# A change to a kernel

A Trainium2 kernel in Tile for eight cores. Each change is traced through the code before it is run; then its result is given, and at the end why.

## The inputs

From the reference program:

~~~python
kernel_name = 'mk_recurrent_d1_jaxref_r8_5989d0'
_drawn_inputs = setup_float32
def setup_float32(seed: int=0):
    np.random.seed(seed)
    _w = jnp.asarray
    def _L0_attn_setup():
        import jax, jax.numpy as jnp
        import numpy as np
        import math
        B, S, DM = (1, 256, 512)
        H, HKV, HD = (32, 8, 128)
        EPS = 1e-06
        NEG_INF = -1e+30
        def _alibi_slopes(n_heads: int) -> np.ndarray:
            start = 2 ** (-2 ** (-(math.log2(n_heads) - 3)))
            return np.array([start * start ** i for i in range(n_heads)], dtype=np.float32)
        def _rmsnorm(t, w):
            tf = t.astype(jnp.float32)
            inv = jax.lax.rsqrt(jnp.mean(tf * tf, axis=-1, keepdims=True) + EPS)
            return (tf * inv * w).astype(t.dtype)
        key = jax.random.key(0)
        ks = jax.random.split(key, 5)
        std = 0.02
        return {'x': jax.random.normal(ks[0], (B, S, DM), dtype=jnp.float32), 'Wq': jax.random.normal(ks[1], (H * HD, DM), dtype=jnp.float32) * std, 'Wk': jax.random.normal(ks[2], (HKV * HD, DM), dtype=jnp.float32) * std, 'Wv': jax.random.normal(ks[3], (HKV * HD, DM), dtype=jnp.float32) * std, 'Wo': jax.random.normal(ks[4], (H * HD, DM), dtype=jnp.float32).T * (std / math.sqrt(2 * 32)), 'q_norm_w': jnp.ones((HD,), dtype=jnp.float32), 'k_norm_w': jnp.ones((HD,), dtype=jnp.float32)}
    _L0_attn_in = _L0_attn_setup()
    def _L0_ffn_setup():
        import jax, jax.numpy as jnp
        import numpy as np
        ALPHA = 32
        R = 16
        SCALING = ALPHA / R
        key = jax.random.key(0)
        k1, k2, k3, k4 = jax.random.split(key, 4)
        B_, S, D = (4, 256, 512)
        H, r, O = (8, R, 512)
        x = jax.random.normal(k1, (B_, S, D), dtype=jnp.float32)
        A = jax.random.normal(k2, (H, r, D), dtype=jnp.float32) * 0.02
        Bm = jax.random.normal(k3, (H, O, r), dtype=jnp.float32) * 0.02
        Wr = jax.random.normal(k4, (H, D), dtype=jnp.float32) * 0.02
        br = jnp.zeros((H,), dtype=jnp.float32)
        return {'x': x, 'A': A, 'B': Bm, 'Wr': Wr, 'br': br}
    _L0_ffn_in = _L0_ffn_setup()
    _d = {'L0_attn_x': _L0_attn_in['x'], 'L0_attn_Wq': _L0_attn_in['Wq'], 'L0_attn_Wk': _L0_attn_in['Wk'], 'L0_attn_Wv': _L0_attn_in['Wv'], 'L0_attn_Wo': _L0_attn_in['Wo'], 'L0_attn_q_norm_w': _L0_attn_in['q_norm_w'], 'L0_attn_k_norm_w': _L0_attn_in['k_norm_w'], 'L0_ffn_A': _L0_ffn_in['A'], 'L0_ffn_B': _L0_ffn_in['B'], 'L0_ffn_Wr': _L0_ffn_in['Wr'], 'L0_ffn_br': _L0_ffn_in['br']}
    _x0 = _d['L0_attn_x']
    _d['L0_attn_x'] = jax.random.normal(jax.random.fold_in(jax.random.key(0), 1), (2, 512, 512), dtype=_x0.dtype)
    del _x0
    return _d
def setup_float32(seed=0):
    import zlib
    import numpy as np
    out = dict(_drawn_inputs(seed))
    spreads = {'L0_attn_q_norm_w': (1.0, 0.6), 'L0_attn_k_norm_w': (1.0, 0.6), 'L0_ffn_br': (0.0, 0.8)}
    factors = {'L0_attn_Wq': 8.0,
     'L0_attn_Wk': 8.0,
     'L0_attn_Wv': 8.0,
     'L0_attn_Wo': 8.0,
     'L0_ffn_A': 8.0,
     'L0_ffn_B': 8.0,
     'L0_ffn_Wr': 8.0}
    for name, (base, spread) in spreads.items():
        noise = np.random.default_rng([zlib.crc32(name.encode()), seed]).standard_normal(out[name].shape)
        drawn = base * np.exp(spread * noise) if base else spread * noise
        out[name] = jnp.asarray(drawn.astype(out[name].dtype))
    for name, factor in factors.items():
        out[name] = (out[name] * factor).astype(out[name].dtype)
    return out
def setup_inputs():
    return {k: jnp.asarray(v).astype(jnp.bfloat16) for k, v in setup_float32(0).items()}
~~~

## The kernel

This version passes the check below.

~~~python
import ml_dtypes
import numpy as np
from concourse import mybir
import concourse.bass as bass
from concourse.libnrt import get_dma_mask_from_physical, logical_to_physical_core_id, PhysicalAddress
BF = mybir.dt.bfloat16
F32 = mybir.dt.float32
AF = mybir.ActivationFunctionType
OP = mybir.AluOpType
AX = mybir.AxisListType
ET = mybir.EngineType
SHIFT = 13.0
GUARD = 68.0 ** 2 / 128.0
ROWMAX = float(np.exp(2.5))
P = 128
def input_shard_spec():
    j = ("core_b", "hbm")
    return {
        "L0_attn_x": ("core_a", None, None),
        "L0_attn_Wq": (j, None),
        "L0_attn_Wk": (j, None),
        "L0_attn_Wv": (j, None),
        "L0_attn_Wo": (None, j),
        "L0_ffn_B": (None, j, None),
    }
def _ranks(arm):
    lg = arm.logical
    base = lg - lg % 8
    return lg % 8, [logical_to_physical_core_id(base + r, arm.node_id_4, trn_type="TRN2") for r in range(8)]
def _engines(src, dst, lo, n):
    m = get_dma_mask_from_physical(src, dst)
    e = [k for k in range(16) if m >> k & 1]
    return sum(1 << k for k in e[lo:lo + n])
class _Plan:
    LAG = 0.13
    def __init__(self, banks):
        self.banks = banks
        self.tasks = {}
    def add(self, name, eng, deps=(), fn=None, take=None, give=(), ready=0.0, extra=0.0):
        opts = eng if isinstance(eng, list) else [eng]
        self.tasks[name] = dict(name=name, opts=opts, deps=tuple(deps), fn=fn, take=take, give=give, ready=ready, extra=extra)
    def solve(self):
        T = self.tasks
        users = {n: [] for n in T}
        for n, t in T.items():
            for d in t["deps"]:
                users[d].append(n)
        rank = {}
        def depth(n):
            if n not in rank:
                t = T[n]
                rank[n] = min(c for _, c in t["opts"]) + t["extra"] + self.LAG + max([depth(u) for u in users[n]], default=0.0)
            return rank[n]
        for n in T:
            depth(n)
        givers = {}
        for n, t in T.items():
            for a in t["give"]:
                givers.setdefault(a, set()).add(n)
        slots = {b: [0.0] * k for b, k in self.banks.items()}
        free, end, used, left, order = {}, {}, {}, set(T), []
        while left:
            cand = []
            for n in left:
                t = T[n]
                if any(d not in end for d in t["deps"]):
                    continue
                base = max([end[d] + self.LAG for d in t["deps"]] + [t["ready"]])
                if t["take"]:
                    if not slots[t["take"]]:
                        continue
                    base = max(base, min(slots[t["take"]]) + self.LAG)
                e, c = min(t["opts"], key=lambda o: max(base, free.get(o[0], 0.0)) + o[1])
                cand.append((max(base, free.get(e, 0.0)), -rank[n], n, e, c))
            assert cand, "no task can start: " + " ".join(sorted(left))
            first = min(c[0] for c in cand)
            best = min(cand)
            same = [c for c in cand if c[3] == best[3] and c[0] <= first + 0.03]
            start, _, n, e, c = min(same, key=lambda c: c[1])
            t = T[n]
            if t["take"]:
                sl = slots[t["take"]]
                sl.remove(min(sl))
                used[n] = t["take"]
            free[e] = start + c
            end[n] = start + c + t["extra"]
            for a in t["give"]:
                givers[a].discard(n)
                if not givers[a]:
                    slots[used[a]].append(max(end[m] for m in T if a in T[m]["give"] and m in end))
            order.append((start, len(order), n, e))
            left.discard(n)
        order.sort()
        self.length = max(end.values())
        return [(n, e) for _, _, n, e in order]
    def issue(self):
        for n, e in self.solve():
            if self.tasks[n]["fn"]:
                self.tasks[n]["fn"](e)
def kernel(tc, ins, outs):
    nc = tc.nc
    out = outs[0]
    x, wq, wk, wv, wo = (ins["L0_attn_" + n] for n in ("x", "Wq", "Wk", "Wv", "Wo"))
    fa, fb, wr, br = (ins["L0_ffn_" + n] for n in ("A", "B", "Wr", "br"))
    qw, kw = ins["L0_attn_q_norm_w"], ins["L0_attn_k_norm_w"]
    pos = np.arange(P)
    rel = pos[None, :] - pos[:, None]
    tab_np = np.zeros((4, P, 2, 4, 4, P), np.float32)
    for c in range(4):
        for i in range(8):
            for d in range(4):
                dd = rel + P * d
                tab_np[c, :, i // 4, d, i % 4, :] = np.where(dd >= 0, np.exp(SHIFT - 2.0 ** (-0.25 * (8 * c + i + 1)) * dd), 0.0)
    tab_t = nc.inline_tensor(tab_np.astype(ml_dtypes.bfloat16), name="decay")
    slope_np = np.zeros((4, P, 8), np.float32)
    for c in range(4):
        for i in range(8):
            slope_np[c, :, i] = 2.0 ** (-0.25 * (8 * c + i + 1)) * P ** 0.5
    slope_t = nc.inline_tensor(slope_np, name="slopes")
    with (
        tc.sbuf_pool(name="cst", bufs=1) as cst,
        tc.sbuf_pool(name="wrk", bufs=4) as wrk,
        tc.sbuf_pool(name="wk8", bufs=8) as wk8,
        tc.sbuf_pool(name="wk2", bufs=2) as wk2,
        tc.sbuf_pool(name="wk20", bufs=12) as wk20,
        tc.psum_pool(name="psR", bufs=2) as psR,
        tc.psum_pool(name="psS", bufs=2) as psS,
        tc.psum_pool(name="psT", bufs=2) as psT,
        tc.psum_pool(name="psV", bufs=2) as psV,
    ):
        xt = cst.tile([P, 4, 512], BF, name="xt")
        xv = x[0].rearrange("(t p) d -> p t d", p=P)
        nc.sync.dma_start(out=xt[:, 0:1, :], in_=xv[:, 0:1, :])
        nc.scalar.dma_start(out=xt[:, 1:2, :], in_=xv[:, 1:2, :])
        nc.sync.dma_start(out=xt[:, 2:3, :], in_=xv[:, 2:3, :])
        nc.scalar.dma_start(out=xt[:, 3:4, :], in_=xv[:, 3:4, :])
        nc.scalar.preload_act_table_set("natural_log_exp_and_others")
        wkn = cst.tile([P, 2, 512], BF, name="wkn")
        nc.sync.dma_start(out=wkn[:], in_=wk[:, :].rearrange("(g p) d -> p g d", p=P))
        wqn = [cst.tile([P, 2, 512], BF, name=f"wqn{i}") for i in range(4)]
        wqv = wq[:, :].rearrange("(i g p) d -> i p g d", i=4, p=P)
        wvn = cst.tile([P, 2, 512], BF, name="wvn")
        qk_w = cst.tile([P, 2], BF, name="qk_w")
        nc.sync.dma_start(out=wqn[0][:], in_=wqv[0])
        nc.sync.dma_start(out=qk_w[:, 0:1], in_=qw[:].rearrange("(p o) -> p o", o=1))
        nc.sync.dma_start(out=qk_w[:, 1:2], in_=kw[:].rearrange("(p o) -> p o", o=1))
        nc.sync.dma_start(out=wqn[1][:], in_=wqv[1])
        nc.sync.dma_start(out=wvn[:], in_=wv[:, :].rearrange("(g p) d -> p g d", p=P))
        pid = nc.sync.partition_id()
        nc.sync.dma_start(out=wqn[2][:], in_=wqv[2])
        dtab = [cst.tile([P, 4, 4, P], BF, name=f"dtab{g}") for g in range(2)]
        tabv = tab_t[bass.ds(pid % 4, 1)].rearrange("o p g d h q -> g (o p) d h q")
        nc.sync.dma_start(out=wqn[3][:], in_=wqv[3])
        nc.sync.dma_start(out=dtab[0][:], in_=tabv[0])
        fan = cst.tile([P, 512], BF, name="fan")
        nc.sync.dma_start(out=fan[:], in_=fa[:, :, :].rearrange("h r d -> (h r) d"))
        wrn = cst.tile([8, 512], BF, name="wrn")
        nc.sync.dma_start(out=wrn[:], in_=wr[:, :])
        brt = cst.tile([P, 8], BF, name="brt")
        nc.sync.dma_start(out=brt[:], in_=br[:].partition_broadcast(P))
        fbn = cst.tile([P, 8, 16], BF, name="fbn")
        nc.sync.dma_start(out=fbn[:], in_=fb[:, :, :].rearrange("h o r -> o h r"))
        won = [cst.tile([P, 2, 1024], BF, name=f"won{i}") for i in range(2)]
        wov = wo[:, :].rearrange("(i g p) d -> i p g d", i=2, p=P)
        for i in range(2):
            nc.sync.dma_start(out=won[i][:], in_=wov[i])
        nc.sync.dma_start(out=dtab[1][:], in_=tabv[1])
        xs = cst.tile([P, 4, P], BF, name="xs")
        nc.sync.dma_start(out=xs[:], in_=xv[:, :, bass.ds((pid % 4) * P, P)])
        slope = cst.tile([P, 8], F32, name="slope")
        nc.sync.dma_start(out=slope[:], in_=slope_t[bass.ds(pid % 4, 1)].rearrange("o p i -> (o p) i"))
        ones = cst.tile([P, P], BF, name="ones")
        nc.vector.memset(ones[:], 1.0)
        warm = cst.tile([P, 512], BF, name="warm")
        nc.vector.memset(warm[:], 0.0)
        epsq = cst.tile([P, 3], F32, name="epsq")
        nc.vector.memset(epsq[:, 0:1], 1e-6)
        nc.vector.memset(epsq[:, 1:2], 1e-5)
        nc.vector.memset(epsq[:, 2:3], P * 1e-6)
        hot = cst.tile([P, 16], BF, name="hot")
        nc.vector.memset(hot[:], 0.0)
        nc.vector.memset(hot[:, 0:16:5], 1.0)
        ident = cst.tile([P, P], BF, name="ident")
        nc.gpsimd.affine_select(out=ident[:], in_=ones[:], pattern=[[1, P]], compare_op=OP.is_equal, fill=0.0, base=0, channel_multiplier=-1)
        vt = cst.tile([P, 4, 2, 129], BF, name="vt")
        nc.gpsimd.memset(vt[:, :, :, 128:129], 1.0)
        wqk = cst.tile([P, 1], F32, name="wqk")
        nc.gpsimd.tensor_tensor(wqk[:], qk_w[:, 0:1], qk_w[:, 1:2], OP.mult)
        wab = cst.tile([P, 1], F32, name="wab")
        gd = cst.tile([P, 2], BF, name="gd")
        nc.gpsimd.memset(gd[:, 0:1], 1.0)
        big = cst.tile([P, 4, 2, 512], BF, name="big")
        recv = cst.tile([P, 4, 4, P], BF, name="recv")
        def warm_up(n):
            for i in range(n):
                ps = psV.tile([P, 512], F32, name="psv")
                nc.tensor.matmul(ps[:], lhsT=ones[:], rhs=warm[:], start=True, stop=True)
        plan = _Plan({"R": 2, "S": 2, "V": 2, "T": 2})
        add = plan.add
        pool = {"R": (psR, "psr"), "S": (psS, "pss"), "V": (psV, "psv"), "T": (psT, "pst")}
        eng = {"dve": nc.vector, "pool": nc.gpsimd}
        bank = {}
        def take(name, tag, shape, dt):
            p, nm = pool[tag]
            bank[name] = p.tile(shape, dt, name=nm)
            return bank[name]
        def copy(e, dst, src):
            if e == "act":
                nc.scalar.copy(dst, src)
            else:
                eng[e].tensor_copy(dst, src)
        EV512 = [("dve", 0.35), ("act", 0.5)]
        EV1024 = [("dve", 0.61), ("act", 0.92)]
        EVF = [("dve", 0.61), ("act", 0.49)]
        st = cst.tile([P, 4, 6], F32, name="st")
        mv = cst.tile([P, 4, 2], F32, name="mv")
        rstd = cst.tile([P, 4], F32, name="rstd")
        xn = cst.tile([P, 4, 512], BF, name="xn")
        xnT = cst.tile([P, 4, 512], BF, name="xnT")
        def ln(t):
            r = rstd[:, t:t + 1]
            def stats(e):
                nc.vector.bn_stats(out=st[:, t, :], in_=xt[:, t, :])
                nc.vector.bn_aggr(out=mv[:, t, :], in_=st[:, t, :])
            def rs(e):
                nc.scalar.activation(out=r, in_=mv[:, t, 1:2], func=AF.Ln, bias=epsq[:, 1:2])
                nc.scalar.activation(out=r, in_=r, func=AF.Exp, scale=-0.5)
            def norm(e):
                nc.vector.tensor_scalar(xn[:, t, :], xt[:, t, :], mv[:, t, 0:1], r, OP.subtract, OP.mult)
            def tr(e):
                ps = take(f"xT{t}", "R", [P, 4, P], BF)
                for c in range(4):
                    nc.tensor.transpose(ps[:, c, :], xn[:, t, c * P:(c + 1) * P], ident[:])
            add(f"st{t}", ("dve", 0.75), fn=stats, ready=2.4 + 0.4 * t)
            add(f"rs{t}", ("act", 0.42), [f"st{t}"], rs)
            add(f"xn{t}", ("dve", 0.33), [f"rs{t}"], norm)
            add(f"xT{t}", ("pe", 0.4), [f"xn{t}"], tr, take="R")
            add(f"xc{t}", EV512, [f"xT{t}"], lambda e: copy(e, xnT[:, :, t * P:(t + 1) * P], bank[f"xT{t}"][:]), give=[f"xT{t}"])
        for t in range(4):
            ln(t)
        XC = [f"xc{t}" for t in range(4)]
        wT = {}
        def weight(nm, nat, ready):
            wT[nm] = cst.tile([P, 2, 4, P], BF, name="wT" + nm)
            def tr(e):
                ps = take("wt" + nm, "T", [P, 2, 4, P], BF)
                for g in range(2):
                    for c in range(4):
                        nc.tensor.transpose(ps[:, g, c, :], nat[:, g, c * P:(c + 1) * P], ident[:])
            add("wt" + nm, ("pe", 0.55), [], tr, take="T", ready=ready)
            add("we" + nm, EV1024, ["wt" + nm], lambda e: copy(e, wT[nm][:], bank["wt" + nm][:]), give=["wt" + nm])
        weight("k", wkn, 4.4)
        weight("q0", wqn[0], 5.2)
        weight("q1", wqn[1], 6.0)
        weight("v", wvn, 6.8)
        weight("q2", wqn[2], 7.6)
        weight("q3", wqn[3], 8.4)
        def project(name, wt, g):
            ps = take(name, "R", [P, 512], F32)
            for c in range(4):
                nc.tensor.matmul(ps[:], lhsT=wt[:, g, c, :], rhs=xnT[:, c, :], start=(c == 0), stop=(c == 3))
        kT = cst.tile([P, 2, 512], BF, name="kT")
        ksq = cst.tile([P, 2, 512], BF, name="ksq")
        ksc = cst.tile([P, 8], F32, name="ksc")
        kmn = cst.tile([P, 1], F32, name="kmn")
        kbad = cst.tile([P, 1], BF, name="kbad")
        flag = cst.tile([P, 1], F32, name="flag")
        rcs = cst.tile([P, 8, 4, 1], F32, name="rcs")
        def guard_row(e):
            nc.vector.tensor_tensor(wab[:], wqk[:], wqk[:], OP.mult)
            nc.vector.tensor_scalar(gd[:, 1:2], wab[:], -1.0, GUARD, OP.mult, OP.add)
        add("gd", ("dve", 0.2), [], guard_row, ready=6.0)
        def key(g):
            add(f"kp{g}", ("pe", 1.07), XC + ["wek"], lambda e: project(f"kp{g}", wT["k"], g), take="R")
            add(f"ksq{g}", ("act", 0.49), [f"kp{g}"], lambda e: nc.scalar.activation(out=ksq[:, g, :], in_=bank[f"kp{g}"][:], func=AF.Square), give=[f"kp{g}"])
            add(f"kT{g}", ("dve", 0.66), [f"kp{g}"], lambda e: nc.vector.tensor_scalar(kT[:, g, :], bank[f"kp{g}"][:], wqk[:], None, OP.mult), give=[f"kp{g}"])
        key(0)
        key(1)
        def k_sums(e):
            pk = take("ks", "S", [P, 8, 2], F32)
            for g in range(2):
                for kb in range(4):
                    nc.tensor.matmul(pk[:, 4 * g + kb, :], lhsT=ksq[:, g, kb * P:(kb + 1) * P], rhs=gd[:], start=True, stop=True)
        def k_scale(e):
            nc.scalar.activation(out=ksc[:], in_=bank["ks"][:, :, 0], func=AF.Ln, scale=1.0, bias=epsq[:, 2:3])
            nc.scalar.activation(out=ksc[:], in_=ksc[:], func=AF.Exp, scale=-0.5)
        def k_bad(e):
            nc.vector.tensor_reduce(kmn[:], bank["ks"][:, :, 1], AX.X, OP.min)
            nc.vector.tensor_scalar(kbad[:], kmn[:], 0.0, None, OP.is_lt)
        def k_count(e):
            nc.tensor.matmul(take("kc", "S", [P, 1], F32)[:], lhsT=ones[:], rhs=kbad[:], start=True, stop=True)
        def k_flag(e):
            nc.vector.tensor_scalar(flag[:], bank["kc"][:], 0.5, None, OP.is_lt)
            nc.vector.tensor_scalar(ksc[:], ksc[:], flag[:], None, OP.mult)
        add("ks", ("pe", 0.25), ["ksq0", "ksq1", "gd"], k_sums, take="S")
        add("kl", ("act", 0.35), ["ks"], k_scale, give=["ks"])
        add("kb", ("dve", 0.3), ["ks"], k_bad, give=["ks"])
        add("kc", ("pe", 0.06), ["kb"], k_count, take="S")
        add("kf", ("dve", 0.3), ["kc", "kl"], k_flag, give=["kc"])
        qT = [cst.tile([P, 4, 512], BF, name=f"qT{g}") for g in range(2)]
        qraw = [cst.tile([P, 4, 512], BF, name=f"qraw{g}") for g in range(2)]
        ivb = [cst.tile([P, 4, 512], F32, name=f"ivb{g}") for g in range(2)]
        iv = [cst.tile([4, 512], F32, name=f"iv{g}") for g in range(2)]
        sqs = {}
        def query(i):
            g, h = i // 4, i % 4
            raw = qraw[g][:, h, :]
            w = f"q{i // 2}"
            def square(e):
                sqs[i] = wk8.tile([P, 512], BF, name="sq")
                eng[e].tensor_tensor(sqs[i][:], raw, raw, OP.mult)
            def qsum(e):
                ps = take(f"qm{4 * g}", "T", [P, 512], F32) if h == 0 else bank[f"qm{4 * g}"]
                nc.tensor.matmul(ps[0:4, :], lhsT=hot[:, 4 * h:4 * h + 4], rhs=sqs[i][:], start=(h == 0), stop=(h == 3))
            add(f"qp{i}", ("pe", 1.07), XC + ["we" + w], lambda e: project(f"qp{i}", wT[w], i % 2), take="R")
            add(f"qc{i}", EVF, [f"qp{i}"], lambda e: copy(e, raw, bank[f"qp{i}"][:]), give=[f"qp{i}"])
            add(f"qs{i}", [("dve", 0.35), ("pool", 1.13)], [f"qc{i}"], square)
            add(f"qm{i}", ("pe", 0.27), [f"qs{i}"] + ([f"qm{i - 1}"] if h else []), qsum, take=None if h else "T")
            add(f"qd{i}", ("sp", 0.75), [f"qn{g}"], lambda e: nc.sync.dma_start(out=ivb[g][:, h, :], in_=iv[g][h:h + 1, :].unsqueeze(1).to_broadcast([1, P, 512])), extra=1.7)
            add(f"qx{i}", ("dve", 0.61), [f"qd{i}"], lambda e: nc.vector.tensor_tensor(qT[g][:, h, :], raw, ivb[g][:, h, :], OP.mult))
        def qnorm(g):
            def fn(e):
                nc.scalar.activation(out=iv[g][:], in_=bank[f"qm{4 * g}"][0:4, :], func=AF.Ln, scale=1.0 / P, bias=epsq[0:4, 0:1])
                nc.scalar.activation(out=iv[g][:], in_=iv[g][:], func=AF.Exp, scale=-0.5)
            add(f"qn{g}", ("act", 1.15), [f"qm{4 * g + 3}"], fn, give=[f"qm{4 * g}"])
        for g in range(2):
            for i in range(4 * g, 4 * g + 4):
                query(i)
            qnorm(g)
        def value(h):
            def fn(e):
                ps = take(f"vp{h}", "R", [P, 2, 2, P], F32)
                for t in range(2):
                    for c in range(4):
                        nc.tensor.matmul(ps[:, t, :, :], lhsT=xnT[:, c, (2 * h + t) * P:(2 * h + t + 1) * P], rhs=wT["v"][:, :, c, :], start=(c == 0), stop=(c == 3))
            add(f"vp{h}", ("pe", 1.1), [f"xc{2 * h}", f"xc{2 * h + 1}", "wev"], fn, take="R")
            add(f"vc{h}", EVF, [f"vp{h}"], lambda e: copy(e, vt[:, 2 * h:2 * h + 2, :, 0:128], bank[f"vp{h}"][:]), give=[f"vp{h}"])
        value(0)
        value(1)
        art = cst.tile([P, 4, 136], BF, name="art")
        fbT = cst.tile([P, P], BF, name="fbT")
        low = cst.tile([P, 4, 136], F32, name="low")
        lg = cst.tile([P, 4, 8], F32, name="lg")
        mx = cst.tile([P, 4], F32, name="mx")
        sm = cst.tile([P, 4], F32, name="sm")
        ls = cst.tile([P, 4, P], BF, name="ls")
        lsT = cst.tile([P, 4, P], BF, name="lsT")
        sg = cst.tile([P, 4, P], F32, name="sg")
        gate = cst.tile([P, 4, P], F32, name="gate")
        def f_w1(e):
            ps = take("fw1", "T", [P, 4, 136], BF)
            for c in range(4):
                nc.tensor.transpose(ps[:, c, 0:128], fan[:, c * P:(c + 1) * P], ident[:])
                nc.tensor.transpose(ps[:, c, 128:136], wrn[:, c * P:(c + 1) * P], ident[0:8, 0:8])
        def f_w2(e):
            nc.tensor.transpose(take("fw2", "T", [P, P], BF)[:], fbn[:].rearrange("p h r -> p (h r)"), ident[:])
        def f_low(h):
            def fn(e):
                ps = take(f"fl{h}", "R", [P, 2, 136], F32)
                for t in range(2):
                    for c in range(4):
                        nc.tensor.matmul(ps[:, t, :], lhsT=xnT[:, c, (2 * h + t) * P:(2 * h + t + 1) * P], rhs=art[:, c, :], start=(c == 0), stop=(c == 3))
            add(f"fl{h}", ("pe", 0.6), XC + ["fw1c"], fn, take="R")
            add(f"flc{h}", [("dve", 0.35), ("act", 0.3)], [f"fl{h}"], lambda e: copy(e, low[:, 2 * h:2 * h + 2, :], bank[f"fl{h}"][:]), give=[f"fl{h}"])
        def f_r1(e):
            nc.vector.tensor_tensor(lg[:], low[:, :, 128:136], brt[:].unsqueeze(1).to_broadcast([P, 4, 8]), OP.add)
            nc.vector.tensor_reduce(mx[:], lg[:], AX.X, OP.max)
            nc.vector.tensor_tensor(lg[:], lg[:], mx[:].unsqueeze(2).to_broadcast([P, 4, 8]), OP.subtract)
        def f_r3(e):
            nc.vector.tensor_reduce(sm[:], lg[:], AX.X, OP.add)
            nc.vector.reciprocal(sm[:], sm[:])
            nc.vector.tensor_tensor(lg[:], lg[:], sm[:].unsqueeze(2).to_broadcast([P, 4, 8]), OP.mult)
        def f_r4(e):
            for t in range(4):
                nc.gpsimd.tensor_tensor(ls[:, t, :].rearrange("p (h r) -> p h r", h=8), low[:, t, 0:128].rearrange("p (h r) -> p h r", h=8), lg[:, t, :].unsqueeze(2).to_broadcast([P, 8, 16]), OP.mult)
        def f_s(e):
            ps = take("fs", "T", [P, 4, P], BF)
            for t in range(4):
                nc.tensor.transpose(ps[:, t, :], ls[:, t, :], ident[:])
        def f_g(e):
            ps = take("fg", "R", [P, 4, P], F32)
            for t in range(4):
                nc.tensor.matmul(ps[:, t, :], lhsT=lsT[:, t, :], rhs=fbT[:], start=True, stop=True)
        def f_g2(e):
            nc.scalar.activation(out=sg[:], in_=sg[:], func=AF.Exp)
            nc.scalar.activation(out=sg[:], in_=sg[:], func=AF.Ln, bias=1.0)
            nc.scalar.activation(out=sg[:], in_=sg[:], func=AF.Exp, scale=-1.0)
        add("fw1", ("pe", 0.35), [], f_w1, take="T", ready=11.5)
        add("fw1c", EV512, ["fw1"], lambda e: copy(e, art[:], bank["fw1"][:]), give=["fw1"])
        add("fw2", ("pe", 0.07), [], f_w2, take="T", ready=12.5)
        add("fw2c", [("dve", 0.14), ("act", 0.2)], ["fw2"], lambda e: copy(e, fbT[:], bank["fw2"][:]), give=["fw2"])
        f_low(0)
        f_low(1)
        add("fr1", ("dve", 0.6), ["flc0", "flc1"], f_r1)
        add("fr2", ("act", 0.15), ["fr1"], lambda e: nc.scalar.activation(out=lg[:], in_=lg[:], func=AF.Exp))
        add("fr3", ("dve", 0.6), ["fr2"], f_r3)
        add("fr4", ("pool", 1.45), ["fr3"], f_r4)
        add("fs", ("pe", 0.27), ["fr4"], f_s, take="T")
        add("fsc", EV512, ["fs"], lambda e: copy(e, lsT[:], bank["fs"][:]), give=["fs"])
        add("fg", ("pe", 0.27), ["fsc", "fw2c"], f_g, take="R")
        add("fg1", ("dve", 0.61), ["fg"], lambda e: nc.vector.tensor_scalar(sg[:], bank["fg"][:], -16.0, 40.0, OP.mult, OP.min))
        add("fg2", ("act", 1.6), ["fg1"], f_g2)
        add("fg3", ("dve", 0.66), ["fg2"], lambda e: nc.vector.scalar_tensor_tensor(gate[:], bank["fg"][:], 16.0, sg[:], OP.mult, OP.mult), give=["fg"])
        woT = cst.tile([P, 8, 512], BF, name="woT")
        def wo_t(hh):
            def fn(e):
                ps = take(f"wo{hh}", "T", [P, 2, 4, P], BF)
                for h in range(2):
                    for o in range(4):
                        col = (2 * hh + h) * P
                        nc.tensor.transpose(ps[:, h, o, :], won[o // 2][:, o % 2, col:col + P], ident[:])
            add(f"wo{hh}", ("pe", 0.55), [], fn, take="T", ready=15.5)
            add(f"woc{hh}", EV1024, [f"wo{hh}"], lambda e: copy(e, woT[:, 2 * hh:2 * hh + 2, :], bank[f"wo{hh}"][:].rearrange("p h o q -> p h (o q)")), give=[f"wo{hh}"])
        for hh in range(4):
            wo_t(hh)
        attnT = [cst.tile([P, 8, P], BF, name=f"attnT{qb}") for qb in range(4)]
        pes, pds, ans = {}, {}, {}
        def tile_of(g, qb, kb):
            u, n = f"{g}{qb}", f"{g}{qb}{kb}"
            def sc(e):
                ps = take("s" + n, "S", [P, 4, P], F32)
                nc.tensor.matmul(ps[:], lhsT=kT[:, g, kb * P:(kb + 1) * P], rhs=qT[g][:, :, qb * P:(qb + 1) * P], start=True, stop=True)
            def ex(e):
                pes[n] = wk8.tile([P, 4, P], BF, name="pe")
                nc.scalar.activation(out=pes[n][:], in_=bank["s" + n][:], func=AF.Exp, scale=ksc[:, 4 * g + kb:4 * g + kb + 1])
            def mul(e):
                pds[n] = wk20.tile([P, 4, P], BF, name="pd")
                eng[e].tensor_tensor(pds[n][:], pes[n][:], dtab[g][:, qb - kb, :, :], OP.mult)
            def av(i):
                def fn(e):
                    a = take(f"a{i}{u}0", "V", [P, 2, 129], F32) if kb == 0 else bank[f"a{i}{u}0"]
                    for h in range(2):
                        nc.tensor.matmul(a[:, h, :], lhsT=pds[n][:, 2 * i + h, :], rhs=vt[:, kb, g, :], start=(kb == 0 and h == 0), stop=(kb == qb and h == 1))
                return fn
            add("s" + n, ("pe", 0.27), [f"qx{4 * g + h}" for h in range(4)] + [f"kT{g}"], sc, take="S")
            add("e" + n, ("act", 0.58), ["s" + n, "kf"], ex, give=["s" + n])
            add("m" + n, [("dve", 0.35), ("pool", 1.13)], ["e" + n], mul, ready=10.5 if g == 0 else 17.0)
            for i in range(2):
                add(f"a{i}{n}", ("pe", 0.14), ["m" + n, "vc0", "vc1"] + ([f"a{i}{u}{kb - 1}"] if kb else []), av(i), take=None if kb else "V")
        def unit(g, qb):
            u = f"{g}{qb}"
            def norm(i):
                def fn(e):
                    if u not in ans:
                        ans[u] = wk8.tile([P, 4, P], BF, name="an")
                    a = bank[f"a{i}{u}0"]
                    rc = rcs[:, 4 * g + qb, 2 * i:2 * i + 2, :]
                    nc.vector.reciprocal(rc, a[:, :, 128:129])
                    nc.vector.tensor_tensor(ans[u][:, 2 * i:2 * i + 2, :], a[:, :, 0:128], rc.to_broadcast([P, 2, P]), OP.mult)
                return fn
            def tr(e):
                pt = take("t" + u, "T", [P, 4, P], BF)
                for h in range(4):
                    nc.tensor.transpose(pt[:, h, :], ans[u][:, h, :], ident[:])
            for kb in range(qb + 1):
                tile_of(g, qb, kb)
            for i in range(2):
                add(f"n{i}{u}", ("dve", 0.48), [f"a{i}{u}{qb}"], norm(i), give=[f"a{i}{u}0"])
            add("t" + u, ("pe", 0.27), ["n0" + u, "n1" + u], tr, take="T")
            add("c" + u, EV512, ["t" + u], lambda e: copy(e, attnT[qb][:, 4 * g:4 * g + 4, :], bank["t" + u][:]), give=["t" + u])
        for g in range(2):
            for qb in (3, 2, 1, 0):
                unit(g, qb)
        def o_proj(qb):
            take(f"o{qb}", "R", [P, 512], F32)
            o_mm(qb)
        def o_mm(qb):
            po = bank[f"o{qb}"]
            for h in range(8):
                nc.tensor.matmul(po[:], lhsT=attnT[qb][:, h, :], rhs=woT[:, h, :], start=(h == 0), stop=(h == 7))
        def evac(qb):
            part = wrk.tile([P, 512], BF, name="part")
            nc.scalar.copy(part[:], bank[f"o{qb}"][:])
            return part
        for qb in (3, 2):
            add(f"o{qb}", ("pe", 2.1), ["c0%d" % qb, "c1%d" % qb] + [f"woc{i}" for i in range(4)], lambda e, qb=qb: o_proj(qb), take="R")
        def scatter(cc, qb, part):
            for arm in tc.SwitchCoreId([ET.Pool], n=512):
                r, ph = _ranks(arm)
                b, j = r // 4, r % 4
                ts = []
                for o in range(4):
                    pa = PhysicalAddress.from_phys(ph[4 * b + o])
                    ts.append(bass.RemoteDMATransfer(
                        dma_engine_mask=_engines(ph[r], ph[4 * b + o], 4 * o, 4),
                        srcs=[part[:, o * P:(o + 1) * P]],
                        dsts=[bass.Dst(recv[:, qb, j, :], rid=pa.rid, pnc=pa.pnc, write_sem=cc.sems[qb].sem)]))
                cc.remote_dma_fused(ts)
        def gather(cc, qb):
            cc.wait_inc(cc.sems[qb], 16, acquire=[recv[:, qb, :, :]])
            f0 = wrk.tile([P, 2, P], F32, name="f0")
            nc.vector.tensor_tensor(f0[:], recv[:, qb, 0:2, :], recv[:, qb, 2:4, :], OP.add)
            f1 = wrk.tile([P, P], F32, name="f1")
            nc.vector.tensor_tensor(f1[:], f0[:, 0, :], f0[:, 1, :], OP.add)
            nc.vector.tensor_tensor(f1[:], f1[:], gate[:, qb, :], OP.mult)
            fin = wrk.tile([P, P], BF, name="fin")
            nc.vector.tensor_tensor(fin[:], f1[:], xs[:, qb, :], OP.add)
            s_ga = cc.sems[4 + qb]
            for arm in tc.SwitchCoreId([ET.Pool], n=512):
                r, ph = _ranks(arm)
                b, j = r // 4, r % 4
                pa = PhysicalAddress.from_phys(ph[0])
                cc.remote_dma_fused([bass.RemoteDMATransfer(
                    dma_engine_mask=_engines(ph[r], ph[0], 0, 8),
                    srcs=[fin[:]],
                    dsts=[bass.Dst(big[:, qb, b, j * P:(j + 1) * P], rid=pa.rid, pnc=pa.pnc, write_sem=s_ga.sem)])])
            for arm in tc.SwitchCoreId([ET.Pool, ET.SP], n=512):
                if arm.logical % 8 == 0:
                    cc.wait_inc(s_ga, 64, acquire=[big[:, qb, :, :]])
                    nc.sync.dma_start(out=out[:, qb * P:(qb + 1) * P, :].rearrange("b p d -> p b d"), in_=big[:, qb, :, :])
        gm = cst.tile([P, 1], F32, name="gm")
        gbad = cst.tile([P, 1], BF, name="gbad")
        redo = cst.tile([P, 1], mybir.dt.int32, name="redo")
        def g_rows(e):
            nc.vector.tensor_reduce(gm[:], rcs[:].rearrange("p a b c -> p (a b c)"), AX.X, OP.max)
            nc.vector.tensor_scalar(gbad[:], gm[:], ROWMAX, None, OP.is_gt)
        def g_count(e):
            nc.tensor.matmul(take("gc", "S", [P, 1], F32)[:], lhsT=ones[:], rhs=gbad[:], start=True, stop=True)
        def g_redo(e):
            nc.vector.tensor_scalar(redo[:], bank["gc"][:], flag[:], -0.5, OP.subtract, OP.is_gt)
        add("gr", ("dve", 0.25), [f"n{i}{g}{qb}" for i in range(2) for g in range(2) for qb in range(4)], g_rows)
        add("gc", ("pe", 0.06), ["gr"], g_count, take="S")
        add("gi", ("dve", 0.15), ["gc"], g_redo, give=["gc"])
        def exact():
            inv = float(P) ** -0.5
            kn = wk2.tile([P, 2, 512], BF, name="kn")
            for g in range(2):
                ss = psS.tile([P, 512], F32, name="pss")
                nc.tensor.matmul(ss[:], lhsT=ones[:], rhs=ksq[:, g, :], start=True, stop=True)
                kv = wk2.tile([P, 512], F32, name="kv")
                nc.scalar.activation(out=kv[:], in_=ss[:], func=AF.Ln, scale=1.0 / P, bias=epsq[:, 0:1])
                nc.scalar.activation(out=kv[:], in_=kv[:], func=AF.Exp, scale=-0.5)
                nc.vector.tensor_tensor(kn[:, g, :], kT[:, g, :], kv[:], OP.mult)
            rel = wk2.tile([P, 512], F32, name="rel")
            nc.gpsimd.iota(rel[:], pattern=[[1, 512]], base=0, channel_multiplier=-1, allow_small_or_imprecise_dtypes=True)
            mask = wk2.tile([P, P], F32, name="mask")
            nc.gpsimd.memset(mask[:], 0.0)
            nc.gpsimd.affine_select(out=mask[:], in_=mask[:], pattern=[[-1, P]], compare_op=OP.is_ge, fill=-1.0e30, base=0, channel_multiplier=1)
            for qb in (3, 2, 1, 0):
                n = (qb + 1) * P
                for h in range(8):
                    g = h // 4
                    ps = psS.tile([P, 512], F32, name="pss")
                    nc.tensor.matmul(ps[:, 0:n], lhsT=qT[g][:, h % 4, qb * P:n], rhs=kn[:, g, 0:n], start=True, stop=True)
                    t = wk2.tile([P, 512], F32, name="t")
                    nc.vector.scalar_tensor_tensor(t[:, 0:n], rel[:, 0:n], slope[:, h:h + 1], ps[:, 0:n], OP.mult, OP.add)
                    nc.vector.tensor_tensor(t[:, qb * P:n], t[:, qb * P:n], mask[:], OP.add)
                    mx1 = wk2.tile([P, 3], F32, name="mx1")
                    nc.vector.tensor_reduce(mx1[:, 0:1], t[:, 0:n], AX.X, OP.max)
                    nc.vector.tensor_scalar(mx1[:, 0:1], mx1[:, 0:1], -inv, None, OP.mult)
                    p = wk2.tile([P, 512], BF, name="p")
                    nc.scalar.activation(out=p[:, 0:n], in_=t[:, 0:n], func=AF.Exp, scale=inv, bias=mx1[:, 0:1], accum_out=mx1[:, 1:2])
                    nc.vector.reciprocal(mx1[:, 2:3], mx1[:, 1:2])
                    nc.vector.tensor_scalar(p[:, 0:n], p[:, 0:n], mx1[:, 2:3], None, OP.mult)
                    pt = psT.tile([P, 4, P], BF, name="pst")
                    for kb in range(qb + 1):
                        nc.tensor.transpose(pt[:, kb, :], p[:, kb * P:(kb + 1) * P], ident[:])
                    pT = wk2.tile([P, 4, P], BF, name="pT")
                    nc.vector.tensor_copy(pT[:, 0:qb + 1, :], pt[:, 0:qb + 1, :])
                    o = psV.tile([P, P], F32, name="psv")
                    for kb in range(qb + 1):
                        nc.tensor.matmul(o[:], lhsT=vt[:, kb, g, 0:128], rhs=pT[:, kb, :], start=(kb == 0), stop=(kb == qb))
                    nc.scalar.copy(attnT[qb][:, h, :], o[:])
            for qb in (3, 2):
                o_mm(qb)
        ALL = {ET.Activation, ET.DVE, ET.PE, ET.Pool, ET.SP}
        with tc.manual_schedule(engines=ALL):
            warm_up(6)
            plan.issue()
        run = nc.values_load(redo[0:1, 0:1], engines=[ET.PE, ET.Activation, ET.DVE, ET.Pool], min_val=0, max_val=1)
        with tc.If(run > 0):
            exact()
        with tc.collective(replica_groups=[list(range(8))], shared_outs=[recv[:], big[:]], sems=8) as cc:
            scatter(cc, 3, evac(3))
            scatter(cc, 2, evac(2))
            o_proj(1)
            gather(cc, 3)
            scatter(cc, 1, evac(1))
            o_proj(0)
            gather(cc, 2)
            scatter(cc, 0, evac(0))
            gather(cc, 1)
            gather(cc, 0)
~~~

## The check

Each version is built for the chip and then run in the instruction-level simulator with its race detector on. The run must end, and the outputs must be finite and agree with the reference within bounds. A version can fail by a data race, a semaphore race, a deadlock, NaN or inf, wrong values, a read of memory that it has not written, or a refusal by the build. The simulator fills memory that was never written with NaN and refuses most reads of bytes that still belong to an earlier tile. Tile gives a tile its slot at its first write; tiles of one tag take their slots in the order in which the code first writes them, while other ready work may be reordered; a deadlock over slots is found when the kernel is built.

## Change 1, to the kernel above

~~~diff
--- before.py
+++ after.py
@@ -195,7 +195,7 @@
             for i in range(n):
                 ps = psV.tile([P, 512], F32, name="psv")
                 nc.tensor.matmul(ps[:], lhsT=ones[:], rhs=warm[:], start=True, stop=True)
-        plan = _Plan({"R": 2, "S": 2, "V": 2, "T": 2})
+        plan = _Plan({"R": 2, "S": 2, "V": 2, "T": 2, "D": 12, "E": 8})
         add = plan.add
         pool = {"R": (psR, "psr"), "S": (psS, "pss"), "V": (psV, "psv"), "T": (psT, "pst")}
         eng = {"dve": nc.vector, "pool": nc.gpsimd}
@@ -414,7 +414,7 @@
         for hh in range(4):
             wo_t(hh)
         attnT = [cst.tile([P, 8, P], BF, name=f"attnT{qb}") for qb in range(4)]
-        pes, pds, ans = {}, {}, {}
+        pes, pds, ans, chain = {}, {}, {}, []
         def tile_of(g, qb, kb):
             u, n = f"{g}{qb}", f"{g}{qb}{kb}"
             def sc(e):
@@ -432,11 +432,12 @@
                     for h in range(2):
                         nc.tensor.matmul(a[:, h, :], lhsT=pds[n][:, 2 * i + h, :], rhs=vt[:, kb, g, :], start=(kb == 0 and h == 0), stop=(kb == qb and h == 1))
                 return fn
-            add("s" + n, ("pe", 0.27), [f"qx{4 * g + h}" for h in range(4)] + [f"kT{g}"], sc, take="S")
-            add("e" + n, ("act", 0.58), ["s" + n, "kf"], ex, give=["s" + n])
-            add("m" + n, [("dve", 0.35), ("pool", 1.13)], ["e" + n], mul, ready=10.5 if g == 0 else 17.0)
+            add("s" + n, ("pe", 0.27), [f"qx{4 * g + h}" for h in range(4)] + [f"kT{g}"] + ["kf"] + chain[-1:], sc, take="S")
+            chain.append("s" + n)
+            add("e" + n, ("act", 0.58), ["s" + n, "kf"], ex, take="E", give=["s" + n])
+            add("m" + n, [("dve", 0.35), ("pool", 1.13)], ["e" + n], mul, take="D", give=["e" + n], ready=10.5 if g == 0 else 17.0)
             for i in range(2):
-                add(f"a{i}{n}", ("pe", 0.14), ["m" + n, "vc0", "vc1"] + ([f"a{i}{u}{kb - 1}"] if kb else []), av(i), take=None if kb else "V")
+                add(f"a{i}{n}", ("pe", 0.14), ["m" + n, "vc0", "vc1"] + ([f"a{i}{u}{kb - 1}"] if kb else []), av(i), take=None if kb else "V", give=["m" + n])
         def unit(g, qb):
             u = f"{g}{qb}"
             def norm(i):
@@ -462,7 +463,7 @@
             for qb in (3, 2, 1, 0):
                 unit(g, qb)
         def o_proj(qb):
-            take(f"o{qb}", "R", [P, 512], F32)
+            take(f"o{qb}", "R" if qb > 1 else "V", [P, 512], F32)
             o_mm(qb)
         def o_mm(qb):
             po = bank[f"o{qb}"]
@@ -470,10 +471,10 @@
                 nc.tensor.matmul(po[:], lhsT=attnT[qb][:, h, :], rhs=woT[:, h, :], start=(h == 0), stop=(h == 7))
         def evac(qb):
             part = wrk.tile([P, 512], BF, name="part")
-            nc.scalar.copy(part[:], bank[f"o{qb}"][:])
+            copy("act" if qb % 2 else "dve", part[:], bank[f"o{qb}"][:])
             return part
-        for qb in (3, 2):
-            add(f"o{qb}", ("pe", 2.1), ["c0%d" % qb, "c1%d" % qb] + [f"woc{i}" for i in range(4)], lambda e, qb=qb: o_proj(qb), take="R")
+        for qb in (3, 2, 1, 0):
+            add(f"o{qb}", ("pe", 2.1), ["c0%d" % qb, "c1%d" % qb] + [f"woc{i}" for i in range(4)], lambda e, qb=qb: o_proj(qb), take="R" if qb > 1 else "V")
         def scatter(cc, qb, part):
             for arm in tc.SwitchCoreId([ET.Pool], n=512):
                 r, ph = _ranks(arm)
@@ -485,7 +486,8 @@
                         dma_engine_mask=_engines(ph[r], ph[4 * b + o], 4 * o, 4),
                         srcs=[part[:, o * P:(o + 1) * P]],
                         dsts=[bass.Dst(recv[:, qb, j, :], rid=pa.rid, pnc=pa.pnc, write_sem=cc.sems[qb].sem)]))
-                cc.remote_dma_fused(ts)
+                cc.remote_dma_fused(ts, local_sem=cc.sems[8])
+                cc.wait_inc(cc.sems[8], 16, acquire_for_writing=[part[:]])
         def gather(cc, qb):
             cc.wait_inc(cc.sems[qb], 16, acquire=[recv[:, qb, :, :]])
             f0 = wrk.tile([P, 2, P], F32, name="f0")
@@ -503,7 +505,8 @@
                 cc.remote_dma_fused([bass.RemoteDMATransfer(
                     dma_engine_mask=_engines(ph[r], ph[0], 0, 8),
                     srcs=[fin[:]],
-                    dsts=[bass.Dst(big[:, qb, b, j * P:(j + 1) * P], rid=pa.rid, pnc=pa.pnc, write_sem=s_ga.sem)])])
+                    dsts=[bass.Dst(big[:, qb, b, j * P:(j + 1) * P], rid=pa.rid, pnc=pa.pnc, write_sem=s_ga.sem)])], local_sem=cc.sems[8])
+                cc.wait_inc(cc.sems[8], 8, acquire_for_writing=[fin[:]], block_collective=(qb == 0))
             for arm in tc.SwitchCoreId([ET.Pool, ET.SP], n=512):
                 if arm.logical % 8 == 0:
                     cc.wait_inc(s_ga, 64, acquire=[big[:, qb, :, :]])
@@ -561,7 +564,7 @@
                     for kb in range(qb + 1):
                         nc.tensor.matmul(o[:], lhsT=vt[:, kb, g, 0:128], rhs=pT[:, kb, :], start=(kb == 0), stop=(kb == qb))
                     nc.scalar.copy(attnT[qb][:, h, :], o[:])
-            for qb in (3, 2):
+            for qb in (3, 2, 1, 0):
                 o_mm(qb)
         ALL = {ET.Activation, ET.DVE, ET.PE, ET.Pool, ET.SP}
         with tc.manual_schedule(engines=ALL):
@@ -570,14 +573,8 @@
         run = nc.values_load(redo[0:1, 0:1], engines=[ET.PE, ET.Activation, ET.DVE, ET.Pool], min_val=0, max_val=1)
         with tc.If(run > 0):
             exact()
-        with tc.collective(replica_groups=[list(range(8))], shared_outs=[recv[:], big[:]], sems=8) as cc:
-            scatter(cc, 3, evac(3))
-            scatter(cc, 2, evac(2))
-            o_proj(1)
-            gather(cc, 3)
-            scatter(cc, 1, evac(1))
-            o_proj(0)
-            gather(cc, 2)
-            scatter(cc, 0, evac(0))
-            gather(cc, 1)
-            gather(cc, 0)
+        with tc.collective(replica_groups=[list(range(8))], shared_outs=[recv[:], big[:]], sems=9) as cc:
+            for qb in (3, 2, 1, 0):
+                scatter(cc, qb, evac(qb))
+            for qb in (3, 2, 1, 0):
+                gather(cc, qb)
~~~

### Trace

1. The hunks, in order.
 - `_Plan({... "D": 12, "E": 8})`: two planner counters are added, with no memory behind them.
 - `chain` is a new list. Task `s` gains the deps `kf` and the previous score. `e` takes E. `m` takes D and gives E. Both `a` tasks give D.
 - `o_proj`: `o1` and `o0` now take tag V, that is pool `psV`, tile name `psv`, [128, 512] F32.
 - `evac`: the copy runs on `act` for odd qb and on `dve` for even qb.
 - The plan now holds `o1` and `o0` as well as `o3` and `o2`.
 - `scatter`/`gather`: `local_sem=cc.sems[8]`, with waits of 16 and 8 guarding `part` and `fin`.
 - `exact()`: `o_mm` now runs for 3, 2, 1, 0.
 - The collective has sems=9, does four scatters and then four gathers, and the `o_proj` calls have left it.

2. Planner counters. E has 8 slots and backs `wk8` tiles named `pe`, with bufs=8; D has 12 and backs `pd` in `wk20`, whose bufs is 12. `used[n]` is set when `e` or `m` takes its slot, before any giver is issued. The D slot comes back only when both `a0` and `a1` of that tile have been issued, because `givers` must be empty. The counts agree with the pools, so the bookkeeping is consistent.

3. Does the chain make a cycle among tasks? `s03` at kb 0 is first, then kb 1 to 3, then unit 02, and so on to `s100`. `kf` needs `kc` and `kl`, which need `ks`, which needs `ksq0`, `ksq1` and `gd`. None of these needs a score. `kc` and `ks` take S before any score can, since every score now waits for `kf`. There is no cycle.

4. Planner tag V. The takers are `a0` and `a1` of each unit at kb 0, and now `o1` and `o0`, which nothing gives back. `o1` needs `c01` and `c11`; `o0` needs `c00` and `c10`. With the chain, units 11 and 10 are the last two to be scored. If `o1` takes one V slot before unit 10 has used both, one slot remains: `a0` of unit 10 takes it, `n010` gives it, `a1` takes it next. `o0` comes after `c10`. If older units still lag, the same single slot serves them in turn. Only both `o` tasks ahead of a lagging unit would trip the assert, and `o0` stands behind the whole score chain. No refusal is seen here, though the solver's exact times cannot be worked out by hand.

5. PSUM space. Pools `psR`, `psS`, `psT` and `psV` have bufs=2 each, one tile name each. A [128, 512] F32 tile is 2 KiB, one bank. That is 8 banks of 8, and the PSUM page of the Trainium skill gives 8 banks per partition. So every tile named `psv` shares exactly two slots, and no ninth bank exists for another one. The new `o1` shape fits one slot.

6. What else uses `psv` after the plan? `warm_up` does, before it, and those tiles are dead by then. The attention tiles end with `n` tasks, also before the end of the plan. Then, in `exact()`, there is `o = psV.tile([P, P], F32, name="psv")`, once per (qb, h): 4 × 8 = 32 tiles. Its first write is the matmul `nc.tensor.matmul(o[:], lhsT=vt[...], ...)`.

7. Question: are both `psv` slots free at that matmul? Follow `bank["o1"]` and `bank["o0"]`.
 - Each is first written in the plan, by `o_proj(1)` and `o_proj(0)`, so each holds a slot when the plan ends: 2 of 2 slots.
 - Each is written again inside `exact()`, by the changed line `for qb in (3, 2, 1, 0): o_mm(qb)`, which reuses `po = bank[f"o{qb}"]`. No new tile is made.
 - Each is last read by `evac(1)` and `evac(0)`, inside the collective, after the `tc.If`.
 
 A tile's release depends on all its accessors. So neither slot is released before `evac`.

8. First trip of `exact()`: qb=3, h=0. The `psS`, `psT` and SBUF tiles can be had: `pss` has its last user, `gc`, done with `g_redo`. `pst` likewise is free after the last `c` task. Then `o` of (3, 0) asks for a `psv` slot and finds `o1` and `o0` in both. It must wait for a release of one of them, which waits for `copy(..., bank["o1"][:])` in `evac(1)`, or the `o0` copy. Those copies come after `exact()`'s `o_mm(1)` and `o_mm(0)`, which rewrite the tiles they read, and the If is scheduled as one unit. `o_mm(1)` in turn reads `attnT[1][:, h, :]`, written by `nc.scalar.copy(attnT[qb][:, h, :], o[:])` from `o` tiles in that same slot. The loop closes: `o` needs the slot, the slot needs `evac`, `evac` needs `o_mm`, and `o_mm` needs `o`. The middle and last trips are never reached.

9. Does it matter that the branch is not expected to run? The contents of `tc.If(run > 0)` are traced and given slots whatever `redo` holds, and slots are settled at build. So the rarely taken path does not excuse it. In the version before, only `o3` and `o2` stayed live over `exact()`, and they sat in `psR`, which `exact()` never asks for; `o1` and `o0` were computed later. The move of `o1` and `o0` into V, held across the If, is what brings the collision.

10. The collective, briefly. A scatter uses engine slices `4 * o, 4` for four destinations, 16 engines, with the local wait of 16 placed straight after it. A gather uses 8 engines, with a wait of 8. If each engine adds one, the counts match, and each wait stands in the arm before the next issue on Pool. `recv` still gets 4 senders × 4 = 16 per qb, `s_ga` 8 × 8 = 64. Semaphore indices run 0 to 8, so sems=9 covers them. How `wait_inc` treats `block_collective` is not shown. Four `part` tiles fit `wrk` bufs=4. The `dve` copy from F32 PSUM to BF in SBUF is a legal VectorE access.

11. Weighing. The slot cycle on `psv` is certain on any schedule, because two live tiles fill two slots around an If that needs a third. It would be met at build, before any data moves. The remaining doubt is the planner's assert or an unseen rule about the semaphore helper, both less likely. The forecast is a deadlock over the `psV` slots, found while the kernel is built.

Verdict before the run: it deadlocks (chance of passing: 4 in 100).

### Result

The version deadlocked.

~~~text
concourse.bass_interp.DeadlockException: Deadlock detected!
Tile psv_994 (needed by I-995, InstMatmult from kernel.py::565) is waiting for a slot of tag 'psv' (without tag= or offset=, a tile's tag is its name) of pool 'psV' (bufs=2); all of that tag's slots are held by psv_911, psv_931.
Tile pT_1042 (needed by I-1043, InstTensorCopy from kernel.py::562) is waiting for a slot of tag 'pT' (without tag= or offset=, a tile's tag is its name) of pool 'wk2' (bufs=2); all of that tag's slots are held by pT_1017, pT_992.
Tile pst_1087 (needed by I-1088, InstMatmult from kernel.py::560) is waiting for a slot of tag 'pst' (without tag= or offset=, a tile's tag is its name) of pool 'psT' (bufs=2); all of that tag's slots are held by pst_1037, pst_1062.
Tile pss_1221 (needed by I-1222, InstMatmult from kernel.py::547) is waiting for a slot of tag 'pss' (without tag= or offset=, a tile's tag is its name) of pool 'psS' (bufs=2); all of that tag's slots are held by pss_1175, pss_1198.
Tile p_1133 (needed by I-1134, InstActivation from kernel.py::555) is waiting for a slot of tag 'p' (without tag= or offset=, a tile's tag is its name) of pool 'wk2' (bufs=2); all of that tag's slots are held by p_1083, p_1108.
Tile t_1177 (needed by I-1178, InstTensorScalarPtr from kernel.py::549) is waiting for a slot of tag 't' (without tag= or offset=, a tile's tag is its name) of pool 'wk2' (bufs=2); all of that tag's slots are held by t_1127, t_1152.
If the tiles on a line above must be live at the same time, raise bufs= for their tag or give some of them another tag.
Core 0, ins I-996, InstMatmult from kernel.py::565 deadlocked waiting for instruction I-995, InstMatmult from kernel.py::565 to start in instruction I-996
Core 0, ins I-997, InstMatmult from kernel.py::565 deadlocked waiting for instruction I-996, InstMatmult from kernel.py::565 to start in instruction I-997
[cut]
~~~

## Trying a fix

Steps 7 and 8 found this fault: psv_994, first written by I-995 at line 565, is the tile `o` of `exact()`, and psv_911 and psv_931 are `o1` and `o0`. The repair must give `o` a tag whose slots are free across the If; `pss` is one, in the same dtype.

~~~diff
--- before.py
+++ after.py
@@ -561,5 +561,5 @@
                     pT = wk2.tile([P, 4, P], BF, name="pT")
                     nc.vector.tensor_copy(pT[:, 0:qb + 1, :], pt[:, 0:qb + 1, :])
-                    o = psV.tile([P, P], F32, name="psv")
+                    o = psS.tile([P, P], F32, name="pss")
                     for kb in range(qb + 1):
                         nc.tensor.matmul(o[:], lhsT=vt[:, kb, g, 0:128], rhs=pT[:, kb, :], start=(kb == 0), stop=(kb == qb))
~~~

`exact()` then asks `psV` for nothing, so `o1` and `o0` may stay live up to `evac`. In `psS` the score tile and `o` alternate over two slots, and each is released by a reader that precedes the next request, so no cycle forms; PSUM stays at 8 banks. The remaining risk is the untested collective: the counts of 16 and 8 on the shared `cc.sems[8]` could be refused or reported as a race. Chance of passing: 77 in 100.

The patched version passed the check.

The run confirms that taking `o` off tag `psv` ends the deadlock and that the check accepts the collective's counts; the patched version was not run on a chip. Whether the run took the branch is not printed; if it did not, the body of `exact()` was built and given slots but its values were not tested. The word "must" in the try is too strict: not holding `o1` and `o0` over the If, as in the first kernel, also avoids the cycle. The patch cures the fault and keeps the whole change. It gives up some freedom inside `exact()`, where scores and `o` now share two slots. Tag `pst`, which already holds F32 tiles in the plan, is another place to mend.

## Why change 1 failed

The message gives one half of the deciding rule: tiles of one tag that must be live together need that many `bufs`. The other half is that a tile keeps its slot until its last accessor is done.

The `exact()` line for `o` is also in the first passing kernel. There `o1` and `o0` were made after the If, under tag R, so no `psv` tile outlived the plan.

On a chip. The build stops while the instructions are being ordered, so no program exists and nothing reaches a chip.

The trace in hindsight. The forecast was right. Steps 7 and 8 decided it: two live `psv` tiles across the If, and a third wanted inside.

Step 8 is false in part at "The middle and last trips are never reached": the message does not show the last of the 32 trips begun, but trips between were begun. The message shows other ready work ordered ahead: `pss_1198` belongs to the tenth trip and `pss_1221`, the eleventh, waits. The first trip itself got as far as its `o` matmul, and later trips stopped at the tiles that the message lists.

Step 10 is false at "each wait stands in the arm before the next issue on Pool". By default `wait_inc` executes nothing and holds no engine; here it holds later writes of `part` or `fin`. Only the gather with qb == 0 passes `block_collective` as true and waits on Pool. The step's remark that this was not shown was fair.

The build got past the planner, and the patched version passed, so the doubts in steps 4 and 11 about the assert and the semaphore helper are settled for this check.

To carry over. When a change keeps a tile live over more code, count that tag's live tiles against `bufs`, including those first written in that code. A conditional block counts too, even if it is seldom run.
